# A change to a kernel

A Trainium2 kernel in raw Bass. Each change is traced through the code before it is run; then its result is given, and at the end why.

## The inputs

From the reference program:

~~~python
kernel_name = 'mk_gps_d1_gnn_r8_6ba634'
~~~

The reference program's inputs, by name, type and shape:

~~~text
x: float32 [6250, 256]
src: int32 [200000]
dst: int32 [200000]
L0_gnn_W_l: float32 [256, 256]
L0_gnn_b_l: float32 [256]
L0_gnn_W_r: float32 [256, 256]
L0_gnn_W_ln: float32 [256, 256]
L0_mix_w_qkv: float32 [256, 768]
L0_mix_b_qkv: float32 [768]
L0_mix_kln_g: float32 [32]
L0_mix_kln_b: float32 [32]
L0_mix_vln_g: float32 [32]
L0_mix_vln_b: float32 [32]
L0_mix_w1: float32 [256, 256]
L0_mix_b1: float32 [256]
L0_mix_w2: float32 [256, 256]
L0_mix_b2: float32 [256]
L0_ffn_Wr: float32 [256, 8]
L0_ffn_W1s: float32 [256, 1024]
L0_ffn_b1s: float32 [1024]
L0_ffn_W2s: float32 [1024, 256]
L0_ffn_b2s: float32 [256]
L0_ffn_W1p: float32 [8, 256, 1024]
L0_ffn_b1p: float32 [8, 1024]
L0_ffn_W2p: float32 [8, 1024, 256]
L0_ffn_b2p: float32 [8, 256]
~~~

## The kernel

This version passes the check below. Parts that the changes do not touch are left out, as marked.

~~~python
import concourse.bass as bass
from concourse import mybir
from contextlib import ExitStack
F32 = mybir.dt.float32
I16 = mybir.dt.int16
I32 = mybir.dt.int32
U32 = mybir.dt.uint32
ALU = mybir.AluOpType
ACT = mybir.ActivationFunctionType
AX = mybir.AxisListType.X
RMAX = bass.bass_isa.ReduceOp.max
IND = bass.IndirectOffsetOnAxis
ds = bass.ds
P = 128
# ... lines 15 to 30 left out
F = 1024
KF = F // P
E, TOPK = 8, 2
AHEAD = 2
# ... lines 35 to 37 left out
BOTH = 2 * P
LAG = -(-(E * (BOTH - 1) + 1) // (TOPK * P))
PICK = LAG + 2
FIRST = PICK + 1
PAIRS = NT + 1 - FIRST
# ... lines 43 to 47 left out
RW = D + 2
def node_steps(eng, p_r, begin, step, plain):
    touched = eng.alloc_register("touched")
    eng.reg_mov(p_r, 0)
    def both(edges):
        with eng.If_lt(p_r, 1):
            step(0, edges, second=False)
        with eng.Else():
            step(eng.snap(p_r, min_val=1, max_val=NT - 1), edges)
        eng.reg_add(p_r, p_r, 1)
    with eng.Fori(KI, NI) as it:
        edges = begin(it)
        eng.reg_mov(touched, edges[1])
        with eng.If_lt(p_r, touched):
            both(edges)
        with eng.Else():
            plain(edges)
    p = eng.snap(p_r, min_val=0, max_val=NT - 1)
    with eng.Fori(p, NT):
        both(None)
    step(NT, None, first=False)
# ... lines 69 to 76 left out
class Own:
    def __init__(self, eng, sem, ready):
        self.eng, self.sem, self.ready = eng, sem, ready
# ... lines 80 to 84 left out
    def settle(self):
        self.eng.wait_ge(*self.ready)
        self.eng.wait_ge(self.sem, self.done)
    def step(self, ins, constant_wait=False):
        ins.then_inc(self.sem, 1)
        self.eng.reg_add(self.done, self.done, 1)
        if constant_wait:
            self.eng.wait_ge(*self.ready)
        self.eng.wait_ge(self.sem, self.done)
def gps_layer(nc, x, idx, dst, wl, bl, wr, wln, wkv, bkv, wq, bq, kvg, kvb, w1, b1, w2, b2, wrt,
# ... lines 95 to 97 left out
    with ctx:
# ... lines 99 to 127 left out
        w1s_s = sb("w1s_s", [P, KD, F])
# ... lines 129 to 139 left out
        at = 0
        w1p_s, w2p_s = [], []
        for h in range(2):
            w1p_s.append(region[:, at:at + KD * F].rearrange("p (k f) -> p k f", f=F))
            w2p_s.append(region[:, at + KD * F:at + 2 * KD * F].rearrange("p (j d) -> p j d", d=D))
            at += 2 * KD * F
        hid2_s = region[:, at:at + 2 * F].rearrange("p (j t) -> p j t", t=BOTH)
        at += 2 * F
        b2p_s = region[:, at:at + E * D].rearrange("p (e d) -> p e d", d=D)
        b1p_s = region[:, at + E * D:at + E * (D + KF)].rearrange("p (e j) -> p e j", j=KF)
        assert at + E * (D + KF) <= NT * D
# ... lines 151 to 168 left out
        rows2_s = sb("rows2_s", [P, 2, RW])
        xfp_s = sb("xfp_s", [P, TOPK, RW])
        yg2_s = wkv_s[:, 0, :].rearrange("p (h d) -> p h d", d=D)
        xgt_s = wkv_s[:, 1, :].rearrange("p (k t) -> p k t", t=BOTH)
# ... lines 173 to 188 left out
        hid_s = work[:, 0:2, :].rearrange("p a (b c) -> p (a b) c", c=P)
        t1_s, t2_s, t3_s, t4_s = (work[:, 2 + i // 2, i % 2 * D:(i % 2 + 1) * D] for i in range(4))
        xt_s = sb("xt_s", [P, 4, P])
        xft_s = sb("xft_s", [P, KD, P])
        yxt_s = (xft_s[:, :, :], xt_s[:, 0:KD, :])
# ... lines 194 to 206 left out
        ri_s = sb("ri_s", [P, E], U32)
        oh_s = sb("oh_s", [P, TOPK, E])
        ohp_s = sb("ohp_s", [P, TOPK, E])
        sel_s = sb("sel_s", [P, E])
        base_s = sb("base_s", [P, E])
        rv_s = sb("rv_s", [P, 16])
        posi_s = sb("posi_s", [P, TOPK], I32)
        tabf_s = late[0:1, 8 * RW:8 * RW + 6 * P].rearrange("p (a b) -> p a b", b=P)
        tabi_s = late[0:1, 8 * RW + 6 * P:8 * RW + 9 * P].bitcast(I32).rearrange("p (a b) -> p a b", b=P)
        bkv_s = act_s[0:1, :, :].rearrange("p a b -> p (a b)")
        nti_s = sb("nti_s", [1, 2, E], I32)
        ntf_s = sb("ntf_s", [1, 4, E])
        p_agg0 = pb("p_agg0", [P, 512])
        p_t = pb("p_t", [P, 4, P])
        p_a = pb("p_a", [P, 4, P])
        p_agg1 = pb("p_agg1", [P, 512])
        p_c = pb("p_c", [P, 2, D])
        p_h = [pb(f"p_h{i}", [P, 4, P]) for i in range(2)]
        p_y = pb("p_y", [P, 2, D])
        p_kv = [(p_a[:, :, :].rearrange("p a b -> p (a b)"), p_c[:, :, :].rearrange("p a b -> p (a b)"),
                 p_h[0][:, :, :].rearrange("p a b -> p (a b)"), p_h[1][:, :, :].rearrange("p a b -> p (a b)"))[i % 4]
# ... lines 228 to 233 stand in the diff
            idx0 idx1 idx2 idx3 oneh pass_ added xoneh xpass
            wk wkc kvt kvtc proj kvn sq ssq ve sd kvp kvs kvc kvcs kvm at atc bqk bqc m1 c1
            xr xnr mean tm tc sage mix1 relu g1 mix2 x2 ve2 sd2 xf xfp txf xfc lg h gl y o ost
            mx ex sel cnt pos pay sc tab
            pick taken rows rin rb dt dtc dh dgl dy dyg dw1 dw2
            bp w1p0 w1p1 w2p0 w2p1 pads tok0 tok1 bias0 bias1 xg0 xg1 yt ytc yh ygl yy yg0 yg1 scat""".split()
        S = {n: sem(f"s_{n}") for n in names}
        s_row = [sem(f"s_row{b}") for b in range(RING)]
        block = ctx.enter_context(nc.Block())
        def rows(ap, t, n=P):
            return ap[ds(t * n, n), :]
        def at_group(it, b):
            return it * -RING + (RING * NI + 1 - b)
        def at_tile(p):
            return p * -1 + (NT - 1)
        loads = [(id_s[:, :], ident), (triu_s[:, :], triu), (valid_s[:, :], valid), (iota_s[:, :], iota),
                 (tcol_s[:, :], tcol), (eoff_s[:, :], eoff), (wl_s[:, :, :], wl),
                 (wr_s[:, :, :], wr), (wln_s[:, :, :], wln), (bl_s[:, :], bl), (wkv_s[:, :, :], wkv),
                 (bkv_s[:, :], bkv), (wq_s[:, :, :], wq), (bq_s[:, :], bq), (kvg_s[:, :], kvg),
                 (kvb_s[:, :], kvb), (w1_s[:, :, :], w1), (b1_s[:, :], b1), (w2_s[:, :, :], w2),
                 (b2_s[:, :], b2), (wrt_s[:, :, :], wrt), (w1s_s[:, :, :], w1s), (b1s_s[:, :], b1s),
# ... lines 255 to 260 left out
        def _(sp):
# ... lines 262 to 291 left out
            unpicked, unpaired = sp.alloc_register("unpicked"), sp.alloc_register("unpaired")
            sp.reg_mov(unpicked, PICK - 1)
            sp.reg_mov(unpaired, FIRST - 1)
            def look_up_pick():
# ... lines 296 to 300 left out
                sp.sem_inc(S["taken"], 1)
            def load_pair(p):
# ... lines 303 to 309 left out
                sp.dma_start(rows2_s[:, :, :], slot_d[ds(o, BOTH), :].rearrange("(h p) w -> p h w", p=P)
                             ).then_inc(S["rows"], 16)
                sp.wait_ge(S["dh"], d * KF)
                sp.dma_start(w1p_s[0], w1p[ds(e, 1), :, :].squeeze(0).rearrange("(k p) f -> p k f", p=P)
# ... lines 314 to 317 left out
            def step(p, edges, first=True, second=True):
                t, done = at_tile(p), p * -1 + NT
                if first:
                    sp.wait_ge(S["x2"], p + 1)
                    sp.dma_start(xr_s[:, :], rows(x, t)).then_inc(S["xr"], 16)
                    sp.dma_start(xnr_s[:, :], rows(xn_d, t)).then_inc(S["xnr"], 16)
                if edges is not None:
                    plain(edges)
                if second and first:
                    if not isinstance(p, int):
                        with sp.If_lt(unpicked, p_r):
                            look_up_pick()
                            load_pair(p)
                if second:
# ... lines 332 to 344 left out
            p_r = sp.alloc_register("tile")
            node_steps(sp, p_r, lambda it: (it, word.now() >> RING), step, plain)
            sp.wait_ge(S["tab"], 1)
            flag, turned = sp.alloc_register("flag"), sp.alloc_register("turned")
            def load_weights(h, s):
                e = sp.value_load(tabi_s[0:1, 0, ds(s, 1)], min_val=0, max_val=E - 1)
                return (lambda: sp.dma_start(w1p_s[1 - h], w1p[ds(e, 1), :, :].squeeze(0).rearrange("(k p) f -> p k f", p=P)
# ... lines 352 to 366 left out
                load_rows(h, h)
            sp.wait_ge(S["dh"], KF * (PAIRS + 1))
            sp.wait_ge(S["dy"], PAIRS + 1)
            for load in load_weights(1, 1):
                load()
            with sp.Fori(0, STEPS // 2) as it:
                for h in range(2):
                    s = 2 * it + h
                    o = sp.value_load(tabi_s[0:1, 1, ds(s + AHEAD, 1)], min_val=0, max_val=SLOTS - P)
                    same = sp.value_load(tabi_s[0:1, 2, ds(s + AHEAD, 1)], min_val=0, max_val=1)
                    sp.reg_mov(turned, sp.snap(s + 1))
                    sp.wait_ge(S[f"tok{h}"], it + 1)
                    sp.wait_ge(S["yt"], turned)
                    sp.dma_start(xg_s[h], slot_d[ds(o, P), :]).then_inc(S[f"xg{h}"], 16)
                    sp.reg_mov(flag, same)
                    with sp.If_lt(flag, 1):
                        first, second = load_weights(h, s + AHEAD)
                        sp.wait_ge(S["yh"], s * KF + KF)
                        first()
                        sp.wait_ge(S["yy"], s + 1)
                        second()
                    with sp.Else():
                        sp.wait_ge(S["yh"], s * KF + KF)
                        sp.dma_start(tick_s[h], w1p[0, 0:1, 0:KF]).then_inc(S[f"w1p{h}"], 16)
                        sp.dma_start(tick_s[2 + h], w1p[0, 0:1, 0:KF]).then_inc(S[f"w2p{h}"], 16)
            for h in range(2):
                sp.wait_ge(S[f"w1p{h}"], 16 * (STEPS // 2 + 1))
                sp.wait_ge(S[f"w2p{h}"], 16 * (STEPS // 2 + 1))
                sp.wait_ge(S[f"xg{h}"], 16 * (STEPS // 2 + 1))
        @block.gpsimd
        def _(pool):
            nc.gpsimd.memset(ones_s[:, :], 1.0).then_inc(S["const"], 1)
            nc.gpsimd.memset(eps_s[:, :], EPS)
            nc.gpsimd.memset(zero_s[:, :], 0.0).then_inc(S["const"], 1)
            for b in range(RING):
                last = nc.gpsimd.memset(ring[b][:, :, D:RW], 1.0)
            last.then_inc(S["const"], 1)
            pool.wait_ge(S["const"], 3)
            for i in (2, 3):
                pool.dma_start(out[NP + i * P // 4:NP + (i + 1) * P // 4, :], zero_s[0:P // 4, :]
                               ).then_inc(S["scat"], 16)
                pool.dma_start(slot_d[SLOTS - P + i:SLOTS - P + i + 1, 0:D], zero_s[0:1, :]).then_inc(S["sc"], 16)
            nc.gpsimd.memset(agg_s[:, :, :], 0.0).then_inc(S["aggz"], 1)
            pool.wait_ge(S["ext"], 1)
            nc.gpsimd.partition_all_reduce(extr_s[:, :], ext_s[:, :], P, RMAX).then_inc(S["extr"], 1)
            pool.wait_ge(S["xnst"], 16 * (NT // XCH))
            turn = pool.alloc_register("turn")
            turn16 = pool.alloc_register("turn16")
# ... lines 415 to 448 left out
            def step(p, edges, first=True, second=True):
                if edges is not None:
                    word.look_up(edges[0] + 1)
                for b in range(RING):
                    if edges is not None:
                        gather_edges(b)
                    if b == 1 and second:
                        with pool.If_lt(unpaired, turn):
# ... lines 457 to 459 left out
                    if b == 2 and second:
                        with pool.If_lt(one, turn):
                            scatter_slots()
                        with pool.If_lt(unpaired, turn):
                            add_pair(1)
                            pool.reg_add(pairs32, pairs32, 32)
                if edges is not None:
# ... lines 467 to 475 left out
            unpaired, pairs, pairs32, stored = (pool.alloc_register(n) for n in ("unpaired", "pairs", "pairs32", "stored"))
            pool.reg_mov(unpaired, FIRST)
            pool.reg_mov(pairs, 1)
            pool.reg_mov(pairs32, 32)
            pool.reg_mov(stored, 16 * (FIRST - 2))
            p_r = pool.alloc_register("tile")
            node_steps(pool, p_r, lambda it: (it, word.now() >> RING), step, next_edges)
# ... lines 483 to 504 left out
        def _(act):
# ... lines 506 to 513 left out
            def copy_xt_kv(m):
# ... lines 515 to 517 left out
                nc.scalar.activation(xt_s[:, m % 2 * 2:m % 2 * 2 + 2, :], p_t[:, 0:2, :], ACT.Identity,
                                     bias=ones_s[:, 0:1]).then_inc(S["kvtc"], 1)
            def plus_one(m):
                act.wait_ge(S["kvn"], m + 1)
                if m >= 2:
                    act.wait_ge(S["kvs"], m - 1)
                nc.scalar.activation(kvp_s[m % 2].rearrange("p c s e -> p (c s e)"), kvn_s, ACT.Identity,
                                     scale=valid_s[:, m:m + 1], bias=valid_s[:, m:m + 1]).then_inc(S["kvp"], 1)
            copy_xt_kv(0)
            for m in range(NT):
                if m + 1 < NT:
                    copy_xt_kv(m + 1)
                if m:
                    plus_one(m - 1)
                act.wait_ge(S["proj"], m + 1)
                if m:
                    act.wait_ge(S["ssq"], m)
                nc.scalar.activation(sq_s, p_kv[m], ACT.Square).then_inc(S["sq"], 1)
                act.wait_ge(S["ssq"], m + 1)
                nc.scalar.activation(sd_s[:, :], ve_s[:, :], ACT.Sqrt, bias=eps_s[:, 0:1], scale=1.0 / HC
                                     ).then_inc(S["sd"], 1)
            plus_one(NT - 1)
            act.wait_ge(S["bqk"], 1)
# ... lines 541 to 569 stand in the diff
                    nc.scalar.activation(rv_s[:, 1:2], rv_s[:, 0:1], ACT.Exp).then_inc(S["ex"], 1)
                def keep_xf():
                    act.wait_ge(S["xf"], p)
                    act.wait_ge(S["sc"], 32 * p)
                    for k in range(TOPK):
                        r = nc.scalar.activation(xfp_s[:, k, 0:D], xf_s[:, :], ACT.Copy)
# ... lines 576 to 616 stand in the diff
                    act.wait_ge(S["ve2"], p + 1)
                    nc.scalar.activation(sd_s[:, 0:1], ve_s[:, 0:1], ACT.Sqrt).then_inc(S["sd2"], 1)
            act.wait_ge(S["span"], 2)
            word = Word(act, word_s[0:1, 0, :], WIDE * NT - 1)
# ... lines 621 to 627 stand in the diff
            copy_xt(0, 0)
            with act.Fori(0, STEPS // 2) as it:
                for h in range(2):
# ... lines 631 to 641 stand in the diff
            own = Own(dve, S["own_dve"], (S["const"], 3))
            for n in ("x2", "o", "pos", "pay", "yg0", "yg1", "rin", "taken", "dyg"):
                dve.sem_inc(S[n], 1)
            dve.wait_ge(S["dstin"], 16)
            def pads_first(to):
                V.tensor_copy(to[:, 0:2 * U], dst32_s[:, NG * U:])
                return V.tensor_copy(to[:, 2 * U:], dst32_s[:, 0:NG * U])
            own.step(pads_first(dst_s))
            own.step(V.tensor_scalar(dst32_s, dst32_s, P - 1, None, ALU.bitwise_and))
            own.step(pads_first(row_s))
            own.step(V.tensor_reduce(ext_s[:, 0:NS], dst_s[:, 0:NS * U].rearrange("p (g u) -> p g u", u=U), AX, ALU.max))
            own.step(V.tensor_reduce(ext_s[:, NS:], dst_s[:, 0:NS * U].rearrange("p (g u) -> p g u", u=U), AX, ALU.min))
            V.tensor_scalar(ext_s[:, NS:], ext_s[:, NS:], -1.0, None, ALU.mult).then_inc(S["ext"], 1)
            with dve.Fori(0, NT // XCH) as c:
                dve.wait_ge(S["xin"], 16 * c + 16)
                for j in range(XCH):
                    i = V.bn_stats(st_s[:, j, :], x_s[:, ds(c * XCH + j, 1), :])
                own.step(i, True)
                for j in range(XCH):
                    i = V.bn_aggr(mv_s[:, j, :], st_s[:, j, :])
                own.step(i)
# ... lines 663 to 679 left out
            dve.sem_inc(S["added"], 1)
# ... lines 681 to 693 left out
            def pack(row, total, spare, terms):
                terms = [(group_of(source, b + shift), float(first * base ** b))
                         for source, shift, first, base in terms for b in range(RING)]
# ... lines 697 to 712 left out
            def hot(g, b, t=None):
                out, rows = onehot[:, b % 2, :, :], iota_s[:, :].unsqueeze(1).to_broadcast([P, U, P])
                to = (row_s if t is None else dst_s)[:, ds(g * U, U)].unsqueeze(2).to_broadcast([P, U, P])
                if t is None:
# ... lines 717 to 770 left out
            def finish(edges, b):
# ... lines 772 to 774 left out
                def ready():
                    dve.wait_ge(S["const"], 3)
                    dve.wait_ge(S["pass_"], g + RING + 1)
                    dve.wait_ge(S["added"], g + 1)
                with dve.If_eq(several[b % 2], 0):
                    ready()
                    add(b, last[b]).then_inc(S["added"], 1)
                with dve.Else():
                    ready()
# ... lines 784 to 820 left out
            with dve.If_lt(several[0], last_r):
# ... lines 822 to 852 left out
            unpicked, unpaired = dve.alloc_register("unpicked"), dve.alloc_register("unpaired")
            for r, v in ((pairs, 0), (picks, 0), (e_next, 0), (e_now, 0), (unpicked, PICK - 1), (unpaired, FIRST - 1)):
                dve.reg_mov(r, v)
            def pair_in():
# ... lines 857 to 862 left out
                V.tensor_copy(stok2_s[:, :], rows2_s[:, :, D:D + 1].squeeze(2).bitcast(I32))
                own.step(V.tensor_copy(gate2_s[:, :], rows2_s[:, :, D + 1:RW].squeeze(2)))
                dve.sem_inc(S["rin"], 1)
# ... lines 866 to 870 left out
            def pick(p):
# ... lines 872 to 885 left out
                dve.sem_inc(S["pick"], 1)
# ... lines 887 to 907 left out
            dve.sem_inc(S["kvc"], 1)
# ... lines 909 to 931 left out
            at = p_t[:, :, :].rearrange("p (c a) b -> p c (a b)", c=KD)
            dve.wait_ge(S["at"], 1)
            for c, a in enumerate((mean_s, t1_s)):
                o = 1 - c
                last = V.tensor_copy(a[:, o * P:(o + 1) * P], at[:, c, o * P:(o + 1) * P])
                last = V.tensor_tensor(a[:, c * P:(c + 1) * P], at[:, c, c * P:(c + 1) * P], id_s[:, :], ALU.add)
            last.then_inc(S["atc"], 1)
            dve.wait_ge(S["m1"], 1)
            V.tensor_copy(m1_s[:, :, :], p_h[0][:, :, :].rearrange("p (c a) b -> p c (a b)", c=2))
            V.tensor_tensor(c1_s[:, :], p_h[1][:, 1, 0:2], b1_s[:, :], ALU.add).then_inc(S["c1"], 1)
            def mean(p, edges):
                t = at_tile(p)
                dve.wait_ge(S["added"], NG + 1 if edges is None else RING * edges[0] + 1)
# ... lines 945 to 992 left out
            def normalise(p):
                own.settle()
                V.tensor_tensor(x2_s[:, :], t2_s[:, :], t4_s[:, :], ALU.add).then_inc(S["x2"], 1)
                dve.wait_ge(S["const"], 3)
                dve.wait_ge(S["x2"], p + 2)
# ... lines 998 to 1039 left out
            def only(least, part):
                with dve.If_lt(least, p_r):
# ... lines 1042 to 1050 left out
            def late_step():
                p = dve.snap(p_r, min_val=0, max_val=NT - 1)
                mean(p, None)
                def routed():
                    p = dve.snap(p_r, min_val=1, max_val=NT - 1)
                    only(unpaired, pair_in)
                    choose(p)
                    only(unpicked, lambda: pick(p))
                    only(unpaired, pair_out)
# ... lines 1060 to 1062 left out
                only(none, lambda: shared_out(dve.snap(p_r, min_val=1, max_val=NT - 1)))
                normalise(p)
                def paid():
                    p = dve.snap(p_r, min_val=1, max_val=NT - 1)
# ... lines 1067 to 1069 left out
                dve.reg_add(p_r, p_r, 1)
            def iteration(edges):
                def node(part):
                    with dve.If_lt(p_r, touched):
                        part(dve.snap(p_r, min_val=0, max_val=NT - 1))
                def follows(part):
                    def checked():
                        with dve.If_lt(p_r, touched):
                            part(dve.snap(p_r, min_val=1, max_val=NT - 1))
                    only(none, checked)
                def enter(p):
                    mean(p, edges)
                    only(unpaired, pair_in)
# ... lines 1083 to 1085 left out
                def place(p):
                    only(unpaired, pair_out)
                    position(p)
                def finish_node(p):
                    gnn_mix(p)
                    only(none, lambda: shared_out(dve.snap(p_r, min_val=1, max_val=NT - 1)))
                    normalise(p)
                def pay(p):
                    only(unpicked, next_bias)
                    payload(p)
                dve.reg_mov(touched, edges[1])
                state(edges, 1)
                finish(edges, 0)
                state(edges, 2)
                narrow(edges, 2)
                node(enter)
                prepare_rest(edges, 1)
                follows(select)
                finish(edges, 1)
                state(edges, 3)
                narrow(edges, 3)
                follows(place)
                prepare_rest(edges, 2)
                prepare_rest(edges, 3)
# ... lines 1110 to 1119 stand in the diff
            dve.sem_inc(S["ex"], 1)
            p_r, touched, none = (dve.alloc_register(n) for n in ("tile", "touched", "none"))
            dve.reg_mov(p_r, 0)
            dve.reg_mov(none, 0)
            with dve.Fori(KI, NI) as it:
                iteration(begin(it))
            with dve.Fori(dve.snap(p_r, min_val=0, max_val=NT - 1), NT):
                late_step()
            closing_step()
            def rows_in(h, s, n):
                dve.wait_ge(S["const"], 3)
                dve.wait_ge(S[f"xg{h}"], 16 * n)
                dve.wait_ge(S[f"yg{h}"], n)
                e = dve.value_load(tabi_s[0:1, 0, ds(s, 1)], min_val=0, max_val=E - 1)
                own.step(V.tensor_copy(gate_s[h][:, :], xg_s[h][:, D + 1:RW]), True)
                own.step(V.tensor_scalar(gb2_s[h], b2p_s[:, ds(e, 1), :].squeeze(1), gate_s[h][:, :], None, ALU.mult),
                         True)
                V.tensor_copy(b1_h[h][:, :], b1p_s[:, ds(e, 1), :].squeeze(1)).then_inc(S[f"bias{h}"], 1)
            dve.wait_ge(S["tab"], 1)
            dve.wait_ge(S["bp"], 32)
            rows_in(0, 0, 1)
            with dve.Fori(0, STEPS // 2) as it:
                for h in range(2):
# ... lines 1143 to 1148 left out
                    dve.wait_ge(S["yy"], s + 1)
# ... lines 1150 to 1152 left out
        def _(pe):
            mm = nc.tensor.matmul
# ... lines 1155 to 1157 left out
            pe.sem_inc(S["pass_"], RING)
# ... lines 1159 to 1161 left out
            def sums(b):
                for u in range(U):
                    m = mm(p_agg[b % 2], onehot[:, b % 2, u, :], ring[b][:, u, :], start=u == 0, stop=u == U - 1)
# ... lines 1165 to 1186 left out
            def transpose(to, of):
                return nc.tensor.transpose(to, of, id_s[:, :])
            def turn_x(m):
                if m:
                    pe.wait_ge(S["kvtc"], m)
                for k in range(KD):
                    t = transpose(p_t[:, k, :], x_s[:, m, k * P:(k + 1) * P])
                t.then_inc(S["kvt"], 1)
            def project(m):
# ... lines 1196 to 1198 left out
                for k in range(KD):
                    p = mm(p_kv[m], xt_s[:, m % 2 * 2 + k, :], wkv_s[:, k, :].rearrange("p (s c e) -> p c s e", s=2, c=KD),
                           start=k == 0, stop=k == KD - 1)
                p.then_inc(S["proj"], 1)
            def k_v(m):
                pe.wait_ge(S["kvp"], m + 1)
                for c in range(KD):
                    t = mm(p_y[:, c, 0:P], kvp_s[m % 2][:, c, 0, :], kvp_s[m % 2][:, c, 1, :], start=False, stop=False,
                           skip_group_check=True)
                t.then_inc(S["kvs"], 1)
            for k in range(KD):
                mm(p_kv[0], ones_s[:, :], wkv_s[:, k, :], start=k == 0, stop=k == KD - 1)
            mm(p_kv[1], ones_s[0:1, :], bkv_s[:, :], start=True, stop=True).then_inc(S["wk"], 1)
            for c in range(KD):
                mm(p_y[:, c, 0:P], zero_s[:, 0:P], zero_s[:, 0:P], start=True, stop=False, skip_group_check=True)
# ... lines 1214 to 1232 left out
            for c in range(KD):
                m = mm(p_y[:, c, 0:P], zero_s[:, 0:P], zero_s[:, 0:P], start=False, stop=True, skip_group_check=True)
            m.then_inc(S["kvs"], 1)
            pe.wait_ge(S["kvc"], 1)
            for c in range(KD):
                m = mm(p_c[:, 0, c * P:(c + 1) * P], hmask_s[:, c, c * P:(c + 1) * P], sums_s[:, c, :], start=True, stop=True)
            m.then_inc(S["kvcs"], 1)
            pe.wait_ge(S["kvm"], 1)
            for c in range(KD):
                m = mm(p_t[:, 2 * c:2 * c + 2, :].rearrange("p a b -> p (a b)"), kv_s[:, c, :], wq_s[:, c, :],
                       start=True, stop=True)
            m.then_inc(S["at"], 1)
            for c in range(KD):
                m = mm(p_h[1][:, 0, c:c + 1], kv_s[:, c, :], bq_s[:, c:c + 1], start=True, stop=True)
            m.then_inc(S["bqk"], 1)
            pe.wait_ge(S["atc"], 1)
            at = (mean_s, t1_s)
            for c in range(KD):
                for k in range(KD):
                    mm(p_h[0][:, 2 * c:2 * c + 2, :].rearrange("p a b -> p (a b)"), at[k][:, c * P:(c + 1) * P], w1_s[:, k, :],
                       start=k == 0, stop=k == KD - 1)
            pe.wait_ge(S["bqc"], 1)
            for c in range(KD):
                for k in range(KD):
                    m = mm(p_h[1][:, 1, c:c + 1], w1_s[:, k, c * P:(c + 1) * P], c_s[:, k:k + 1],
                           start=k == 0, stop=k == KD - 1)
            m.then_inc(S["m1"], 1)
            for n in ("mix2", "y", "dt", "dy"):
                pe.sem_inc(S[n], 1)
            pe.sem_inc(S["h"], KF)
            pe.sem_inc(S["dh"], KF)
            pairs, unpaired = pe.alloc_register("pairs"), pe.alloc_register("unpaired")
            pe.reg_mov(pairs, 0)
            pe.reg_mov(unpaired, FIRST - 1)
            pe.wait_ge(S["c1"], 1)
            def transpose_xf(p):
                pe.wait_ge(S["xf"], p)
                pe.wait_ge(S["tc"], p + 1)
                for k in range(KD):
                    m = transpose(p_t[:, k, :], xf_s[:, k * P:(k + 1) * P])
                m.then_inc(S["txf"], 1)
            def transpose_xn_mean(p):
# ... lines 1275 to 1277 left out
                for k in range(KD):
                    transpose(p_t[:, k, :], xnr_s[:, k * P:(k + 1) * P])
                for k in range(KD):
                    m = transpose(p_t[:, 2 + k, :], mean_s[:, k * P:(k + 1) * P])
                m.then_inc(S["tm"], 1)
            def logits(p):
                pe.wait_ge(S["xfc"], p)
                pe.wait_ge(S["pos"], p)
                for k in range(KD):
                    m = mm(p_c[:, 0, 0:E], xft_s[:, k, :], wrt_s[:, k, :], start=k == 0, stop=k == KD - 1)
                m.then_inc(S["lg"], 1)
            def sage(p):
                pe.wait_ge(S["tc"], p + 2)
                pe.wait_ge(S["x2"], p + 1)
                for j in range(KD):
                    for k in range(KD):
                        mm(p_a[:, j, :], wl_s[:, k, j * P:(j + 1) * P], xt_s[:, 2 + k, :], start=k == 0, stop=False)
                    for k in range(KD):
                        m = mm(p_a[:, j, :], wr_s[:, k, j * P:(j + 1) * P], xt_s[:, k, :], start=False, stop=k == KD - 1)
                m.then_inc(S["sage"], 1)
            def mix_hidden(p, second):
                if second:
                    pe.wait_ge(S["pos"], p + 1)
                for j in range(KD):
                    for k in range(KD):
                        m = mm(p_c[:, 1, j * P:(j + 1) * P], m1_s[:, k, j * P:(j + 1) * P], xt_s[:, k, :],
                               start=k == 0, stop=k == KD - 1)
                m.then_inc(S["mix1"], 1)
            def gnn(p):
                pe.wait_ge(S["relu"], p + 2)
                for j in range(KD):
                    mm(p_gnn, act_s[:, j, :], wln_s[:, j, :], start=j == 0, stop=j == KD - 1)
            def mix(p):
                pe.wait_ge(S["g1"], p + 2)
                for j in range(KD):
# ... lines 1313 to 1326 stand in the diff
            def pair_no():
# ... lines 1328 to 1347 stand in the diff
                d = pair_no()
                if j == 0:
                    pe.wait_ge(S["dw2"], 16 * d + 16)
                    pe.wait_ge(S["o"], p)
                pe.wait_ge(S["dgl"], d * KF + (j + 1))
                for h in range(2):
                    m = mm(p_y[:, h, :], hid2_s[:, j, h * P:(h + 1) * P], w2p_s[0][:, j, :],
                           start=j == 0 and h == 0, stop=j == KF - 1, skip_group_check=True)
                if j == KF - 1:
                    m.then_inc(S["dy"], 1)
            def step(p, edges, first=True, second=True):
                def sum_group(b):
                    if edges is not None:
                        aggregate(edges, b)
                def count():
                    pe.wait_ge(S["sel"], p)
                    mm(p_c[:, 0, E:2 * E], triu_s[:, :], sel_s[:, :], start=True, stop=True)
# ... lines 1365 to 1396 stand in the diff
                    if not isinstance(p, int):
                        with pe.If_lt(unpaired, p_r):
# ... lines 1399 to 1428 stand in the diff
            p_r = pe.alloc_register("tile")
            node_steps(pe, p_r, begin, step, plain)
            pe.wait_ge(S["o"], NT + 1)
            pe.wait_ge(S["added"], NG + 1)
            def transposes(s, h, n):
                pe.wait_ge(S[f"xg{h}"], 16 * n)
                for k in range(KD):
# ... lines 1436 to 1444 stand in the diff
                pe.wait_ge(S["ytc"], s + 1)
# ... lines 1446 to 1472 stand in the diff
def kernel(**inputs):
    import numpy as np
    import concourse.bacc as bacc
    from concourse.bass_utils import run_bass_kernel_spmd as run
    v = {k: np.asarray(a) for k, a in inputs.items()}
    def by_rows(w):
        return w.reshape(w.shape[0] // P, P, -1).transpose(1, 0, 2)
    def column(b):
        return b.reshape(-1, P).T
    def wide(b):
        return np.broadcast_to(b.reshape(1, -1), (P, b.size))
    qkv = v["L0_mix_w_qkv"].reshape(D, HEADS, 3, HC)
    bqkv = v["L0_mix_b_qkv"].reshape(HEADS, 3, HC)
    x = np.zeros((NP, D), np.float32)
    x[:NODES] = v["x"]
    src = np.zeros((NG + RING) * U * P, np.int32)
    src[:EDGES] = v["src"]
    dst = np.full((NG + 2) * U * P, NP - 1, np.int32)
    dst[:EDGES] = v["dst"]
    slot0 = np.zeros((SLOTS, 2), np.int32)
    slot0[:, 0] = NP + np.arange(SLOTS) % P
# ... lines 1494 to 1531 left out
~~~

## The check

Each version is built for the chip and then run in the instruction-level simulator with its race detector on. The run must end, and the outputs must be finite and agree with the reference within bounds. A version can fail by a data race, a semaphore race, a deadlock, NaN or inf, wrong values, a read of memory that it has not written, or a refusal by the build. The simulator fills memory that was never written with NaN and refuses most reads of bytes that still belong to an earlier tile.

## Change 1, to the kernel above

~~~diff
--- before.py
+++ after.py
@@ -228,6 +228,10 @@
                 for i in range(NT)]
         p_agg = (p_agg0[:, 0:RW], p_agg1[:, 0:RW])
         p_mix, p_gnn = (p_a[:, i:i + 2, :].rearrange("p a b -> p (a b)") for i in (0, 2))
+        HALF = KF // 2
+        up_bank = (p_h[0], p_h[1], p_a)
+        h_wide = [up_bank[j // 2 % 3][:, j % 2 * 2:j % 2 * 2 + 2, :].rearrange("p a b -> p (a b)") for j in range(KF)]
+        h_one = [p_h[j // HALF][:, j % HALF, :] for j in range(KF)]
         y_bank = (p_y[:, 0, :], p_agg1[:, 0:D])
         WIDE, SEVERAL = 2 ** RING, 4 ** RING
         names = """wts const dstin xin xn xnst aggz ext extr span own_dve
@@ -541,29 +545,35 @@
             nc.scalar.activation(c_s[:, 0:2], p_h[1][:, 0, 0:2], ACT.Copy).then_inc(S["bqc"], 1)
             for n in ("tc", "relu", "g1"):
                 act.sem_inc(S[n], 1)
-            act.sem_inc(S["gl"], KF + 1)
+            act.sem_inc(S["gl"], KF)
             act.sem_inc(S["xfp"], 1)
             pairs, unpaired = act.alloc_register("pairs"), act.alloc_register("unpaired")
             act.reg_mov(pairs, 0)
             act.reg_mov(unpaired, FIRST - 1)
-            def pair(between=None):
+            def pair(at, between):
                 act.reg_add(pairs, pairs, 1)
                 k = act.snap(pairs, min_val=1, max_val=PAIRS)
                 act.wait_ge(S["dt"], k + 1)
-                nc.scalar.activation(xgt_s[:, :, :].rearrange("p k t -> p (k t)"), p_a[:, :, :].rearrange("p a b -> p (a b)"),
+                nc.scalar.activation(xgt_s[:, :, :].rearrange("p k t -> p (k t)"), p_t[:, :, :].rearrange("p a b -> p (a b)"),
                                      ACT.Copy).then_inc(S["dtc"], 1)
                 act.wait_ge(S["rb"], k)
                 for j in range(KF):
-                    if between is not None and j == KF // 2:
+                    if j == at:
                         between()
-                    act.wait_ge(S["dh"], k * KF + j + 1)
-                    nc.scalar.activation(hid2_s[:, j, :], p_h[j % 2][:, 0:2, :].rearrange("p a b -> p (a b)"), ACT.Gelu,
+                    if j % 2 == 0:
+                        act.wait_ge(S["dh"], k * KF + j + 2)
+                    nc.scalar.activation(hid2_s[:, j, :], h_wide[j], ACT.Gelu,
                                          bias=b1_h[0][:, j:j + 1]).then_inc(S["dgl"], 1)
             def step(p, edges, first=True, second=True):
+                def copy_xf():
+                    act.wait_ge(S["txf"], p)
+                    act.wait_ge(S["y"], p)
+                    nc.scalar.activation(xft_s[:, :, :], p_t[:, 0:2, :], ACT.Copy).then_inc(S["xfc"], 1)
                 def gelus(*js):
                     for j in js if second else ():
-                        act.wait_ge(S["h"], p * KF + j + 1)
-                        nc.scalar.activation(hid_s[:, j, :], p_h[(j + 1) % 2][:, 0, :], ACT.Gelu,
+                        if j % HALF == 0:
+                            act.wait_ge(S["h"], p * KF + j + HALF)
+                        nc.scalar.activation(hid_s[:, j, :], h_one[j], ACT.Gelu,
                                              bias=b1s_s[:, j:j + 1]).then_inc(S["gl"], 1)
                 def exps():
                     act.wait_ge(S["mx"], p)
@@ -576,41 +586,36 @@
                     r.then_inc(S["xfp"], 1)
                 nc.scalar.activation(warm_s[:, :], zero_s[:, 0:1], ACT.Gelu)
                 if second:
-                    act.wait_ge(S["txf"], p)
-                    act.wait_ge(S["y"], p)
-                    nc.scalar.activation(xft_s[:, :, :], p_t[:, 0:2, :], ACT.Copy).then_inc(S["xfc"], 1)
-                    if not first:
-                        keep_xf()
                     if not isinstance(p, int):
                         with act.If_lt(unpaired, p_r):
-                            pair()
+                            pair(HALF, copy_xf)
+                        with act.Else():
+                            copy_xf()
                     elif p >= FIRST:
-                        pair(exps)
-                gelus(0, 1)
+                        pair(HALF, copy_xf)
+                        keep_xf()
+                        exps()
+                gelus(0, 1, 2, 3)
                 if first:
                     act.wait_ge(S["tm"], p + 1)
                     act.wait_ge(S["mix2"], p + 1)
                     nc.scalar.activation(xt_s[:, :, :], p_t[:, :, :], ACT.Copy).then_inc(S["tc"], 1)
-                gelus(2, 3)
+                gelus(4, 5, 6, 7)
                 if first:
                     act.wait_ge(S["sage"], p + 1)
                     for j in range(KD):
                         r = nc.scalar.activation(act_s[:, j, :], p_a[:, j, :], ACT.Relu, bias=bl_s[:, j:j + 1])
                     r.then_inc(S["relu"], 1)
-                gelus(4)
                 if first:
                     act.wait_ge(S["mix1"], p + 1)
                     for j in range(KD):
                         r = nc.scalar.activation(act_s[:, 2 + j, :], p_c[:, 1, j * P:(j + 1) * P], ACT.Gelu,
                                                  bias=c1_s[:, j:j + 1])
                     r.then_inc(S["g1"], 1)
-                gelus(5)
                 if second and first:
                     keep_xf()
-                gelus(6)
                 if edges is not None:
                     word.look_up(edges[0] + 1)
-                gelus(7)
                 if second and first:
                     exps()
                 if first:
@@ -621,7 +626,6 @@
             word.look_up(KI)
             p_r = act.alloc_register("tile")
             node_steps(act, p_r, lambda it: (it, word.now() >> RING), step, lambda edges: word.look_up(edges[0] + 1))
-            act.sem_inc(S["ygl"], 2)
             def copy_xt(s, h):
                 act.wait_ge(S["yt"], s + 1)
                 nc.scalar.activation(yxt_s[h], p_t[:, 0:KD, :], ACT.Copy).then_inc(S["ytc"], 1)
@@ -631,11 +635,12 @@
                     s = 2 * it + h
                     act.wait_ge(S[f"bias{h}"], it + 1)
                     for j in range(KF):
-                        act.wait_ge(S["yh"], s * KF + j + 1)
-                        nc.scalar.activation(hid_s[:, j, :], p_h[j % 2][:, 0, :], ACT.Gelu,
+                        if j == HALF:
+                            copy_xt(s + 1, 1 - h)
+                        if j % HALF == 0:
+                            act.wait_ge(S["yh"], s * KF + j + HALF)
+                        nc.scalar.activation(hid_s[:, j, :], h_one[j], ACT.Gelu,
                                              bias=b1_h[h][:, j:j + 1]).then_inc(S["ygl"], 1)
-                        if j == KF // 2:
-                            copy_xt(s + 1, 1 - h)
         @block.vector
         def _(dve):
             V = nc.vector
@@ -1110,10 +1115,10 @@
                 finish(edges, 2)
                 look_up(edges[0] + 1)
                 prepare(edges, 4, later=True)
-                node(finish_node)
                 prepare_rest(edges, 4)
                 finish(edges, 3)
                 prepare_next(at_group(edges[0], RING + 1))
+                node(finish_node)
                 follows(pay)
                 with dve.If_lt(p_r, touched):
                     dve.reg_add(p_r, p_r, 1)
@@ -1313,14 +1318,12 @@
                     m = mm(p_mix, act_s[:, 2 + j, :], w2_s[:, j, :], start=j == 0, stop=j == KD - 1)
                 m.then_inc(S["mix2"], 1)
             def shared_up(p, j):
-                if j >= 2:
-                    pe.wait_ge(S["gl"], p * KF + j)
                 for k in range(KD):
-                    m = mm(p_h[(j + 1) % 2][:, 0, :], w1s_s[:, k, j * P:(j + 1) * P], xft_s[:, k, :],
+                    m = mm(h_one[j], w1s_s[:, k, j * P:(j + 1) * P], xft_s[:, k, :],
                            start=k == 0, stop=k == KD - 1)
                 m.then_inc(S["h"], 1)
             def shared_down(p, j):
-                pe.wait_ge(S["gl"], p * KF + j + 2)
+                pe.wait_ge(S["gl"], p * KF + j + 1)
                 m = mm(p_y[:, 0, :], hid_s[:, j, :], w2s_s[:, j, :], start=j == 0, stop=j == KF - 1)
                 if j == KF - 1:
                     m.then_inc(S["y"], 1)
@@ -1328,20 +1331,22 @@
                 return pe.snap(pairs, min_val=0, max_val=PAIRS - 1)
             def pair_rows(p):
                 pe.wait_ge(S["rows"], 16 * pair_no() + 16)
-                pe.wait_ge(S["x2"], p + 1)
+                pe.wait_ge(S["tc"], p + 1)
                 for h in range(2):
                     for k in range(KD):
-                        m = transpose(p_a[:, 2 * k + h, :], rows2_s[:, h, k * P:(k + 1) * P])
+                        m = transpose(p_t[:, 2 * k + h, :], rows2_s[:, h, k * P:(k + 1) * P])
                 m.then_inc(S["dt"], 1)
-            def pair_up(j):
+            def pair_up(p, j):
                 d = pair_no()
                 if j == 0:
                     pe.wait_ge(S["dtc"], d + 1)
                     pe.wait_ge(S["dw1"], 16 * d + 16)
-                if j >= 2:
-                    pe.wait_ge(S["dgl"], d * KF + (j - 1))
+                if j == 4:
+                    pe.wait_ge(S["x2"], p + 1)
+                if j == 6:
+                    pe.wait_ge(S["dgl"], d * KF + 2)
                 for c in range(KD):
-                    m = mm(p_h[j % 2][:, 0:2, :].rearrange("p a b -> p (a b)"), w1p_s[0][:, c, j * P:(j + 1) * P], xgt_s[:, c, :],
+                    m = mm(h_wide[j], w1p_s[0][:, c, j * P:(j + 1) * P], xgt_s[:, c, :],
                            start=c == 0, stop=c == KD - 1)
                 m.then_inc(S["dh"], 1)
             def pair_down(p, j):
@@ -1365,32 +1370,38 @@
                     mm(p_c[:, 0, 2 * E:3 * E], ones_s[:, :], sel_s[:, :], start=True, stop=True
                        ).then_inc(S["cnt"], 1)
                 def first_half():
-                    pair_rows(p)
+                    for j in range(4):
+                        pair_up(p, j)
+                    transpose_xf(p)
+                    for j in (4, 5):
+                        pair_up(p, j)
+                    for j in (0, 1):
+                        pair_down(p, j)
                     logits(p)
-                    pair_up(0)
-                    pair_up(1)
-                    if not first:
-                        count()
-                    for j in range(KF // 2):
+                    for j in (6, 7):
+                        pair_up(p, j)
+                def second_half():
+                    for j in range(2, KF):
                         pair_down(p, j)
-                        pair_up(j + 2)
-                def second_half():
-                    for j in range(KF // 2, KF):
-                        pair_down(p, j)
-                        if j + 2 < KF:
-                            pair_up(j + 2)
                     pe.reg_add(pairs, pairs, 1)
+                if second:
+                    if not isinstance(p, int):
+                        with pe.If_lt(unpaired, p_r):
+                            pair_rows(p)
+                    elif p >= FIRST:
+                        pair_rows(p)
                 sum_group(0)
                 if second:
-                    transpose_xf(p)
                     if not isinstance(p, int):
                         with pe.If_lt(unpaired, p_r):
                             first_half()
                         with pe.Else():
+                            transpose_xf(p)
                             logits(p)
                     elif p >= FIRST:
                         first_half()
                     else:
+                        transpose_xf(p)
                         logits(p)
                 sum_group(1)
                 if second:
@@ -1399,30 +1410,35 @@
                             second_half()
                     elif p >= FIRST:
                         second_half()
-                    if first:
-                        count()
-                    shared_up(p, 0)
-                    shared_up(p, 1)
+                    for j in range(HALF):
+                        shared_up(p, j)
+                    count()
                 sum_group(2)
                 if first:
                     transpose_xn_mean(p)
                 if second:
+                    for j in range(HALF, KF):
+                        shared_up(p, j)
                     pe.wait_ge(S["o"], p)
                     pe.wait_ge(S["dyg"], pe.snap(pairs, min_val=0, max_val=PAIRS) + 1)
-                for j in range(KF):
-                    if second:
+                    shared_down(p, 0)
+                    shared_down(p, 1)
+                if first:
+                    sage(p)
+                    mix_hidden(p, second)
+                if second:
+                    shared_down(p, 2)
+                    shared_down(p, 3)
+                if first:
+                    sum_group(3)
+                    gnn(p)
+                if second:
+                    shared_down(p, 4)
+                if first:
+                    mix(p)
+                if second:
+                    for j in range(5, KF):
                         shared_down(p, j)
-                        if j + 2 < KF:
-                            shared_up(p, j + 2)
-                    if j == 1 and first:
-                        sage(p)
-                    if j == 2 and first:
-                        mix_hidden(p, second)
-                    if j == 3 and first:
-                        gnn(p)
-                    if j == 4 and first:
-                        mix(p)
-                sum_group(3)
             def plain(edges):
                 for b in range(RING):
                     aggregate(edges, b)
@@ -1436,9 +1452,8 @@
                     m = transpose(p_t[:, k, :], xg_s[h][:, k * P:(k + 1) * P])
                 m.then_inc(S["yt"], 1)
             def up(s, h, j):
-                pe.wait_ge(S["ygl"], s * KF + j + 1)
                 for k in range(KD):
-                    m = mm(p_h[j % 2][:, 0, :], w1p_s[1 - h][:, k, j * P:(j + 1) * P], yxt_s[h][:, k, :],
+                    m = mm(h_one[j], w1p_s[1 - h][:, k, j * P:(j + 1) * P], yxt_s[h][:, k, :],
                            start=k == 0, stop=k == KD - 1)
                 m.then_inc(S["yh"], 1)
             def ready(s, h, n):
@@ -1446,27 +1461,26 @@
                 pe.wait_ge(S[f"w1p{h}"], 16 * n)
             transposes(0, 0, 1)
             ready(0, 0, 1)
-            up(0, 0, 0)
-            up(0, 0, 1)
+            for j in range(HALF):
+                up(0, 0, j)
             with pe.Fori(0, STEPS // 2) as it:
                 for h in range(2):
                     s = 2 * it + h
+                    transposes(s + 1, 1 - h, it + 1 + h)
+                    for j in range(HALF, KF):
+                        up(s, h, j)
                     pe.wait_ge(S[f"yg{h}"], it + 1)
                     pe.wait_ge(S[f"w2p{h}"], 16 * it + 16)
                     for j in range(KF):
-                        pe.wait_ge(S["ygl"], s * KF + j + 3)
+                        if j == HALF:
+                            ready(s + 1, 1 - h, it + 1 + h)
+                            for i in range(HALF):
+                                up(s + 1, 1 - h, i)
+                        pe.wait_ge(S["ygl"], s * KF + j + 1)
                         m = mm(y_bank[h], hid_s[:, j, :], w2p_s[1 - h][:, j, :],
                                start=j == 0, stop=j == KF - 1)
                         if j == KF - 1:
                             m.then_inc(S["yy"], 1)
-                        if j + 2 == KF:
-                            ready(s + 1, 1 - h, it + 1 + h)
-                        if j + 2 < KF:
-                            up(s, h, j + 2)
-                        else:
-                            up(s + 1, 1 - h, j + 2 - KF)
-                        if j == KF // 2 - 1:
-                            transposes(s + 1, 1 - h, it + 1 + h)
 _WEIGHTS = ["wl", "bl", "wr", "wln", "wkv", "bkv", "wq", "bq", "kvg", "kvb", "w1", "b1", "w2", "b2", "wrt",
             "w1s", "b1s", "w2s", "b2s", "w1p", "b1p", "w2p", "b2p"]
 _CONSTS = ["ident", "triu", "valid", "iota", "tcol", "eoff", "hmask", "slot0"]
~~~

### Trace

1. The diff, in order.
- New views: `up_bank` = (p_h0, p_h1, p_a), `h_wide[j]` (256 columns), `h_one[j]` (128 columns), `HALF` = 4.
- ACT: `gl` preset is KF instead of KF+1. `pair` reads p_t into xgt_s, waits `dh` once per two chunks and calls `copy_xf` at j=4. `gelus` waits `h` once per four.
- ACT `step`: the xft copy moves into `copy_xf`; the closing step runs pair, keep_xf, exps.
- ACT expert loop: `ygl` preset 2 is gone, `yh` is waited per half, and `copy_xt` comes before gelu 4.
- DVE: `node(finish_node)` moves after `finish(edges, 3)` and `prepare_next`.
- PE: `shared_up` and `up` lose their waits. `pair_rows` writes p_t under `tc` and runs before `sum_group(0)`. `pair_up` uses three banks. `count`, `sum_group(3)` and the down matmuls are reordered.
- PE expert loop: transposes first, up chunks in halves.

2. Views. j = 0,1 map to p_h0, 2,3 to p_h1, 4,5 to p_a, 6,7 to p_h0 again. Each wide slice is 256 fp32 columns, half of a 2 KiB bank. `h_one` puts 0..3 in p_h0 and 4..7 in p_h1. Two or four groups share a bank, but each ends before the next `start` in it. The Trainium skill's PSUM page says that a start clears only written-bits, not data, so finished slices survive.

3. Presets. `gl` holds KF before p=1. `shared_down(1, 0)` waits 8+0+1 = 9, the first gelu; j=7 waits 16, the eighth. `ygl` now starts at 0 and s=0, j=0 waits 1. `h` starts at 8; at p=1 gelu 0 waits 12, after shared_up 0..3, and gelu 4 waits 16. `dh` starts at 8; pair k=1 waits 10, 12, 14, 16. `dgl` has no preset; j=6 waits d*8+2. All agree.

4. Bank use in one pair. PE writes p_h0 (0,1), then p_h1 (2,3). ACT's first gelu waits until both halves of p_h0 are written, so can it collide with PE? PE is then in p_h1, p_t or p_a. `pair_up(6)` returns to p_h0 only after `pe.wait_ge(S["dgl"], d * KF + 2)`, when gelus 0 and 1 have completed. ACT reads 6 only at `dh` +8. The bank rule holds.

5. p_a for chunks 4,5. DVE reads p_a in the node mix of p-1. `pe.wait_ge(S["x2"], p + 1)` at j=4 counts one preset plus normalise(0..p-1), the same count that previously guarded p_a. The next writer is `sage(p)`, after `second_half`, whose `pair_down` waits `dgl` through chunk 7. No open reader remains.

6. p_t. `pair_rows` waits `tc` >= p+1: preset 1 plus ACT copies for 0..p-1, so the previous readers are done. ACT copies all of p_t under `dt` >= k+1 and raises `dtc`. `pair_up(0)` waits `dtc` before `transpose_xf` overwrites p_t. `copy_xf` then reads slices 0:2, and `logits` waits `xfc` before PE goes on. At p = NT the `tc` wait is NT+1, exactly preset plus NT copies.

7. Does moving `copy_xf` later expose hid2_s or xft_s? The old `y` wait stood before the pair; now gelus 0..3 write hid2_s first. Their readers were the previous pair's down matmuls. ACT first waits `dt`, raised by a later PE transpose, and TensorE matmuls start and complete in program order as the Trainium skill's TensorE page states. xft_s is still written after `act.wait_ge(S["y"], p)`, past the last shared_up of p-1. Covered.

8. Deadlock across PE and ACT in a pair step. PE: rows, sum 0, up 0..3, transpose_xf, up 4,5, down 0,1, logits, up 6,7. ACT: xgt, gelu 0..3, copy_xf, gelu 4..7. Gelu 0 needs `dh` +2 and `rb`; copy_xf needs txf, which precedes up 4. Logits needs xfc, which needs only up 0..3. Gelu 6 needs up 6,7, which follow logits. There is no cycle.

9. DVE against that. finish(0) needs sum 0, which precedes any wait on this node's DVE work. enter then runs pair_in; its printed lines end with `rin`, and the line raising `rb` is not printed. The old gelus waited the same `rb` before sum 1 as well. select needs lg, before sum 1. place needs dy and cnt; `second_half`, four unguarded shared_up and `count` precede sum 2. So `prepare_rest(edges, 2)` is reachable before PE needs it.

10. The moved finish_node. finish(3) waits for sum 3, now before `gnn`. Does sum 3 wait on finish_node(p)? PE before it needs `o` >= p, `dyg`, `gl` to p*8+4, tc, x2 >= p+1 and pos p+1; all come from the previous node or earlier in the iteration. mix2 and y come later on PE without DVE's finish_node. PE at p+1 needs x2 only at pair_up(4), after its sum 0. The body of `prepare_next` is left out; it already stood before `pay`.

11. shared_up without waits. p_h0 was last read by pair gelus 6,7, or by the previous node's gelus 0..3. `pair_down(7)` waited dgl, and `shared_down(p-1, 7)` waited all of `gl`. p_h1 likewise. While ACT reads p_h0 for gelus 0..3, PE writes p_h1 with shared_up 4..7. At p=1 the setup reads of p_h are behind `c1`.

12. ACT order: gelus 0..3, tc, gelus 4..7, relu, g1. PE: up 0..3, sum 2, xn/mean transposes, up 4..7, down 0,1, sage. tc comes before gelu 4, and its transposes before up 4. sage needs tc; relu needs sage; gnn needs relu; mix needs g1. No wait points backwards. The entry waits of `transpose_xn_mean` are left out, but logits already waited xfc.

13. Closing step: `pair`, `keep_xf`, `exps`. The pair needs no exps or count. PE reaches `count` after `second_half` without needing cnt or `dyg` first; `dyg` is waited later. The DVE closing body is left out. PE's printed operations up to count need only sel from it besides the pair inputs. keep_xf's `sc` wait is now after the pair, so it holds the pair up less than before.

14. Expert loop, s=0: up 0..3 go to p_h0 after ytc >= 1. Transposes of s=1 reuse p_t, already copied. up 4..7 go to p_h1. Down 0..3 wait ygl 1..4; at j=4 `ready` waits ytc >= 2, given by ACT's copy before gelu 4. up(1, 0..3) then overwrites p_h0, whose four gelus are finished by ygl 4. ACT meanwhile reads p_h1. At s=1, up 4..7 reuse p_h1 after ygl 8.

15. hid_s there: gelu (s+1, 0..3) waits yh (s+1)*8+4, after down(s, 0..3); gelu 4..7 wait +8, after all of down(s). yxt_s[1-h] is rewritten after gelu 0 waited yh s*8+4, past the last up of s-1. SP's `yh` >= s*8+8 still means all eight chunks of s, because up(s+1) follows.

16. Earlier `transposes(s + 1, ...)` waits for xg of s+1, issued in SP's step s-1 after tok and yt >= s. PE has already finished s-1, so yy = s is available. SP asks nothing of PE's step s before that load. The final trip asks for 16*(STEPS/2+1), which SP's ahead loads supply.

17. Forecast: counts, banks and orders close. The riskiest new access is the p_h0 reuse by pair chunks 6,7, closed by `pe.wait_ge(S["dgl"], d * KF + 2)`. Remaining doubt lies in left-out DVE and Pool bodies that might order against the moved `finish_node`. A pass is expected.

Verdict before the run: it passes the check (chance of passing: 85 in 100).

### Result

The version failed with a semaphore race.

~~~text
SemaphoreRace: SP (I-964) increments semaphore 189:s_w2p1 from 208 to 224 and is not ordered after PE (I-13095)'s wait for it >= 208, which can be met by SP (I-964) (incremented it to 208) and also by this update: on hardware the wait may pass after either.
~~~

## Trying a fix

SP's step s = 2 * it + h raises `w2p{h}` to 16 * (it + 2). In the message, 208 is what PE awaits at it = 12, h = 1, that is s = 25; 224 is SP's increment of that same step. In the `sp.Else()` branch the tick into `tick_s[2 + h]` waits only for `yh` >= s * KF + KF, with no `yy` wait. Before the change `up(s, h, 7)` followed PE's `w2p{h}` wait, so that count proved the wait passed. The change puts all `up(s, h, 4..7)` ahead of the wait, so SP may raise 224 while PE still waits for 208. For `yh` to prove that again, the last `up` of s must follow the wait. Moving the wait does that and keeps SP's branch as it is. `w1p{h}` is waited in `ready`, before `up(s, h, 0)`, and needs nothing.

~~~diff
--- before.py
+++ after.py
@@ -1468,8 +1468,8 @@
                     s = 2 * it + h
                     transposes(s + 1, 1 - h, it + 1 + h)
+                    pe.wait_ge(S[f"w2p{h}"], 16 * it + 16)
                     for j in range(HALF, KF):
                         up(s, h, j)
                     pe.wait_ge(S[f"yg{h}"], it + 1)
-                    pe.wait_ge(S[f"w2p{h}"], 16 * it + 16)
                     for j in range(KF):
                         if j == HALF:
~~~

The eighth `yh` increment of step s now follows PE's `w2p{h}` wait, so both the tick and its next write to `tick_s[2 + h]` are ordered. No count changes. The load awaited was issued in SP's step s - 2 under `yy` >= s - 1, already given, so no cycle appears. The message comes late, in the expert loop; what remains open is a second fault in that loop or its left-out DVE and Pool lines. Chance of passing: 88 in 100.

The patched version passed the check.

The run confirms that moving PE's `w2p{h}` wait ahead of the four `up` calls closes the race; the patched version was not run on a chip. It cures the fault. By the printed waits, `sp.wait_ge(S["yy"], s + 1)` ahead of SP's second tick would also serve. The forecast's "under `yy` >= s - 1" fits neither ticks nor the load made before the loop for s = 1. A tick of step s - 2 waits for `yh` >= (s - 1) * KF, which PE has also given by then, and the load for s = 1 waits for `dh` and `dy`, so the conclusion that no cycle appears stands.

## Why change 1 failed

The deciding rule is the check's: of equal increments by DMAs, one that a `>=` wait did not count must be ordered after that wait, or after the increments that it counted. A full `yh` used to supply the first, because `up(s, h, j + 2)` stood in the down loop. SP's If branch has its own protection, `sp.wait_ge(S["yy"], s + 1)` before `second()`.

The Trainium skill's DMA page says that increments of two DMAs in flight on one semaphore can fill a count early. The message names I-964 for both increments, and only the tick lacks the `yy` wait, so the reported pair is two ticks, which load no weights.

The trace in hindsight. Step 15 fell short, though the count that it states is true: "SP's `yh` >= s*8+8 still means all eight chunks of s, because up(s+1) follows." It recounted the chunks but not the other duty of that wait, proof that PE had passed the w2p wait. Step 1 listed "up chunks in halves" without noting that chunks 4..7 had crossed that wait, and step 16 checked only xg and the final totals. Step 17's "counts, banks and orders close" was therefore false, and it placed the doubt in the DVE and Pool bodies. Step 10's "only at pair_up(4)" is also inexact, since `sage` waits for x2 too, but that is after sum 0 as well and played no part in the failure.

Reading SP's two branches side by side shows it: the If branch has a `yy` wait before its w2p increment and the Else branch has none, so the Else tick leans on `yh` alone.

To carry over. When work that raises a semaphore is moved ahead of a wait on the same engine, find every other engine that takes that semaphore as proof the wait has passed. Check each branch that then increments the waited semaphore, dummy ticks included.
